# A change to a kernel

A Trainium2 kernel in raw Bass. Each change is traced through the code before it is run; then its result is given, and at the end why.

## The inputs

The reference program's inputs, by name, type and shape:

~~~text
L0_attn_x: float32 [4, 2048, 256]
L0_attn_qkv_w: float32 [256, 768]
L0_attn_qkv_b: float32 [768]
L0_attn_out_w: float32 [256, 256]
L0_attn_out_b: float32 [256]
L0_ffn_gate_w: float32 [16, 256]
L0_ffn_gate_bias: float32 [16]
L0_ffn_w1: float32 [16, 192, 256]
L0_ffn_w2: float32 [16, 256, 192]
L0_ffn_w3: float32 [16, 192, 256]
L0_ffn_ws1: float32 [192, 256]
L0_ffn_ws2: float32 [256, 192]
L0_ffn_ws3: float32 [192, 256]
L0_c: float32 [4, 256]
L0_wmod: float32 [256, 1536]
~~~

## The kernel

This version passes the check below. Parts that the changes do not touch are left out, as marked.

~~~python
from contextlib import ExitStack
import numpy as np
import concourse.bass as bass
from concourse import mybir
F32 = mybir.dt.float32
I32 = mybir.dt.int32
U32 = mybir.dt.uint32
BF16 = mybir.dt.bfloat16
ALU = mybir.AluOpType
ACT = mybir.ActivationFunctionType
AX = mybir.AxisListType
B, T, D, H, HD = 4, 2048, 256, 16, 16
N = B * T
NT = N // 128
E, I, G = 16, 192, 4
NE = E + 1
TOPK = 4
PARTS = 2
FIRST = (0, 32)
TILES = (32, 32)
MT = max(TILES)
NI = tuple(n * TOPK + E - 1 for n in TILES)
BIG = 1e30
EPS = 1e-5
class Queues:
    ENGINES = ("sync", "tensor", "vector", "scalar", "gpsimd")
    def __init__(self, nc, ctx):
        self.nc, self.ctx = nc, ctx
        self.q = {e: [] for e in self.ENGINES}
        self.sem, self.count = {}, {}
    def add(self, engine, fn, after=(), mark=None, dma=False):
        if mark is not None:
            if mark not in self.sem:
                self.sem[mark] = self.ctx.enter_context(self.nc.semaphore(mark))
                self.count[mark] = 0
            self.count[mark] += 16 if dma else 1
        flat = [x for t in after if t is not None for x in ([t] if isinstance(t[0], str) else t)]
        self.q[engine].append((fn, tuple(flat), mark, 16 if dma else 1))
        return None if mark is None else (mark, self.count[mark])
    def everything(self):
        return list(self.count.items())
    def pause(self, engine, tokens):
        self.q[engine].append((None, tuple(tokens), None, 0))
    def play(self, engine, eng):
        seen = {}
        for fn, after, mark, inc in self.q[engine]:
# ... lines 47 to 55 left out
class Arena:
    def __init__(self, nc, start):
        self.nc, self.at, self.n = nc, start, 0
    def __call__(self, name, shape, dt):
        size = int(np.prod(shape[1:])) * (2 if dt == BF16 else 4)
        size = (size + 31) // 32 * 32
        t = self.nc.alloc_sbuf_tensor_at(name, shape, dt, offset=self.at)
        self.at += size
        return t
def program(nc, x, wqk, wv, bqk, bv, wo, ob, gw, gbias, w13, w2, cT, wmod, ropec, ropes, consts, fconst, out):
    def scratch(name, shape, dt=F32):
        return nc.dram_tensor(name, shape, dt, kind="Internal").ap()
    parts_d = scratch("qk_parts", [B, H, 2, 3, HD, T], BF16)
    v_d = scratch("v_rows", [B, 4, 128, T // 128, 68])
# ... lines 70 to 72 left out
    mod_d = scratch("mod_rows", [4, B, D])
# ... lines 74 to 76 left out
    with ExitStack() as ctx:
        Q = Queues(nc, ctx)
        PB = ctx.enter_context(nc.psum_tensor("PB", [128, 8, 512], F32))
        A = Arena(nc, (int(nc.sbuf_base) + 31) // 32 * 32)
        ident = A("ident", [128, 128], F32)
        identb = A("identb", [128, 128], BF16)
        m1 = A("m1", [128, 128], BF16)
        mhalf = A("mhalf", [128, 4], F32)
        mT = A("mT", [128, 4, 4], F32)
        obB = A("obB", [128, 256], F32)
        wo_s = A("wo_s", [128, 4, 256], F32)
        phase_start = A.at
        wm_s = A("wm_s", [128, 2, 1536], F32)
        cT_s = A("cT_s", [128, 2, 4], F32)
        ce = A("ce", [128, 2, 4], F32)
        cd = A("cd", [128, 2, 4], F32)
        cr = A("cr", [128, 2, 4], F32)
        sc = A("sc", [128, 2, 4], F32)
        scb = A("scb", [128, 2, 4, 128], F32)
        cons = A("cons", [128, 2, 128], F32)
        graw = A("graw", [1, 4, 4, 256], F32)
        gneg = A("gneg", [1, 4, 256], F32)
        gsg = A("gsg", [1, 4, 256], F32)
        wqk_s = A("wqk_s", [128, 2, 512], F32)
        wv_s = A("wv_s", [128, 2, 256], F32)
        bqk_s = A("bqk_s", [128, 4], F32)
        bvB = A("bvB", [128, 256], F32)
        rC = A("rC", [128, T], F32)
        rS = A("rS", [128, T], F32)
        xt = A("xt", [128, 2, 4, 256], F32)
        st6 = A("st6", [128, 2, 4, 6], F32)
        mv = A("mv", [128, 2, 4, 2], F32)
        ve = A("ve", [128, 2, 4], F32)
        rstd = A("rstd", [128, 2, 4], F32)
        xn = A("xn", [128, 2, 4, 256], F32)
        hT = A("hT", [128, 2, 2, 512], F32)
        ta = A("ta", [128, 2, 512], F32)
        tb = A("tb", [128, 2, 512], F32)
        r = A("r", [128, 2, 4, 512], F32)
        pe_ = A("pe_", [128, 2, 4, 512], F32)
        pt = A("pt", [128, 2, 3, 4, 512], BF16)
        vst = A("vst", [128, 2, 4, 4, 68], F32)
        def load(dst, src, mark, after=()):
            return Q.add("sync", lambda e: e.dma_start(dst, src), after=after, mark=mark, dma=True)
        load(cT_s[:, :, :], cT, "l_mod")
        load(cons[:, :, :], consts, "l_mod")
        t_mod = load(wm_s[:, :, :], wmod.rearrange("(k p) n -> p k n", p=128), "l_mod")
        xch = x.rearrange("(c t p) d -> c p t d", t=4, p=128)
        x_free = [None, None]
        tx = {}
        def load_x(c):
            tx[c] = load(xt[:, c % 2], xch[c], f"l_x{c % 2}", [x_free[c % 2]])
        load_x(0)
        load_x(1)
        load(wqk_s[:, :, :], wqk.rearrange("(k p) n -> p k n", p=128), "l_w")
        load(wv_s[:, :, :], wv.rearrange("(k p) n -> p k n", p=128), "l_w")
        load(bqk_s[:, :], bqk, "l_w")
        load(bvB[:, :], bv.partition_broadcast(128), "l_w")
        load(obB[:, :], ob.partition_broadcast(128), "l_w")
        load(wo_s[:, :, :], wo, "l_w")
        load(rC[:, :], ropec, "l_w")
        t_w = load(rS[:, :], ropes, "l_w")
        t = Q.add("scalar", lambda e: e.activation(ce[:, :, :], cT_s[:, :, :], ACT.Exp, scale=-1.0),
                  after=[t_mod], mark="c_exp")
        t = Q.add("vector", lambda e: e.tensor_scalar(cd[:, :, :], ce[:, :, :], 1.0, None, ALU.add), after=[t, t_mod], mark="c_v")
        t = Q.add("vector", lambda e: e.reciprocal(cr[:, :, :], cd[:, :, :]), after=[t], mark="c_v")
        t = t_sc = Q.add("vector", lambda e: e.tensor_tensor(sc[:, :, :], cT_s[:, :, :], cr[:, :, :], ALU.mult), after=[t], mark="c_v")
        Q.add("vector", lambda e: e.tensor_copy(ident[:, :], cons[:, 0, :]), mark="c_k")
        Q.add("vector", lambda e: e.tensor_copy(identb[:, :], cons[:, 0, :]), mark="c_k")
        Q.add("vector", lambda e: e.tensor_copy(m1[:, :], cons[:, 1, :]), mark="c_k")
        t_k = Q.add("vector", lambda e: e.memset(mhalf[:, :], -0.5), mark="c_k")
        Q.add("vector", lambda e: e.memset(vst[:, :, :, :, :], 1.0), mark="c_k")
        t_vst = ("c_k", Q.count["c_k"])
        for n, (kind, f) in enumerate([(k, f) for k in (0, 1) for f in (0, 1)]):
            for k in (0, 1):
                col = kind * 256 + f * 128
                t = Q.add("tensor", lambda e, n=n, k=k, col=col: e.matmul(
                    PB[:, 7, 4 * n:4 * n + 4], wm_s[:, k, col:col + 128], sc[:, k, :], start=k == 0, stop=k == 1),
                    after=[t_mod, t_sc], mark="m_mod")
        t = Q.add("vector", lambda e: e.tensor_copy(mT[:, :, :], PB[:, 7, 0:16].rearrange("p (n b) -> p n b", b=4)),
                  after=[t], mark="c_m")
        t_mT = Q.add("vector", lambda e: e.tensor_scalar(mT[:, 2:4, :], mT[:, 2:4, :], 1.0, None, ALU.add), after=[t], mark="c_m")
        t_gate = t_mT
        for n, kind in enumerate((2, 5, 3, 4)):
            for b in range(4):
                for k in (0, 1):
                    t = Q.add("tensor", lambda e, k=k, b=b, kind=kind, n=n: e.matmul(
                        PB[0:1, 3 + b // 2 + 2 * (n % 2), 256 * (b % 2):256 * (b % 2) + 256], sc[:, k, b:b + 1],
                        wm_s[:, k, kind * 256:kind * 256 + 256], start=k == 0, stop=k == 1), after=[t_gate], mark="m_gate")
            src = PB[0:1, 3 + 2 * (n % 2):5 + 2 * (n % 2), :].rearrange("p a (b d) -> p (a b) d", d=256)
            dst = graw[:, n]
            if n == 3:
                t = Q.add("vector", lambda e, dst=dst, src=src: e.tensor_scalar(dst, src, 1.0, None, ALU.add), after=[t], mark="c_g")
            else:
                t = Q.add("vector", lambda e, dst=dst, src=src: e.tensor_copy(dst, src), after=[t], mark="c_g")
            if n < 2:
                t = Q.add("vector", lambda e, dst=dst: e.tensor_scalar(gneg[:, :, :], dst, -1.0, None, ALU.mult), after=[t], mark="c_g")
                t = Q.add("vector", lambda e, dst=dst: e.tensor_scalar(gsg[:, :, :], dst, 0.0, 2.0, ALU.is_ge, ALU.mult), after=[t], mark="c_g")
                t = Q.add("vector", lambda e, dst=dst: e.tensor_tensor(gneg[:, :, :], dst, gneg[:, :, :], ALU.max), after=[t], mark="c_g")
                t = Q.add("vector", lambda e: e.tensor_scalar(gneg[:, :, :], gneg[:, :, :], 0.25, None, ALU.max), after=[t], mark="c_g")
                t = Q.add("vector", lambda e, dst=dst: e.scalar_tensor_tensor(
                    out=dst, in0=gsg[:, :, :], scalar=-1.0, in1=gneg[:, :, :], op0=ALU.add, op1=ALU.mult), after=[t], mark="c_g")
            t_gate = t
        t_modd = Q.add("sync", lambda e: e.dma_start(mod_d.rearrange("(o n) b d -> o n b d", o=1), graw[:, :, :, :]),
                       after=[t], mark="w_mod", dma=True)
        tp_free = [None, None]
        qk_free = [None] * 4
        v_free = [None] * 2
        hT_free = [None, None]
        r_free = [None, None]
        pe_free = [None, None]
        pt_free = [None, None]
        vst_free = [None, None]
        xn_free = [None, None]
        ro = [None, None]
        now = {}
        def p_norm(c):
            s = c % 2
            for i in range(4):
                t = Q.add("vector", lambda e, i=i: e.bn_stats(st6[:, s, i, :], xt[:, s, i, :]), after=[tx[c]], mark="ln")
            for i in range(4):
                t = Q.add("vector", lambda e, i=i: e.bn_aggr(mv[:, s, i, :], st6[:, s, i, :]), after=[t], mark="ln")
            t = Q.add("vector", lambda e: e.tensor_scalar(ve[:, s, :], mv[:, s, :, 1], EPS, None, ALU.add), after=[t], mark="ln")
            now["rs", c] = Q.add("gpsimd", lambda e: e.tensor_tensor(rstd[:, s, :], ve[:, s, :], mhalf[:, :], ALU.pow),
                                 after=[t, t_k], mark="rs")
        def p_rows(c):
            s, b = c % 2, c // 4
            for i in range(4):
                t = Q.add("vector", lambda e, i=i: e.tensor_scalar(
                    xn[:, s, i, :], xt[:, s, i, :], mv[:, s, i, 0:1], rstd[:, s, i:i + 1], ALU.subtract, ALU.mult),
                    after=[now["rs", c], xn_free[s]], mark="xn")
            x_free[s] = t
            if c + 2 < 16:
                load_x(c + 2)
            for f in (0, 1):
                for i in range(4):
                    tt = Q.add("tensor", lambda e, i=i, f=f: e.transpose(
                        PB[:, f, 128 * i:128 * i + 128], xn[:, s, i, 128 * f:128 * f + 128], ident[:, :]),
                        after=[t, t_k, tp_free[f]], mark="tp")
                th = Q.add("scalar", lambda e, f=f: e.activation(
                    hT[:, s, f, :], PB[:, f, :], ACT.Identity, bias=mT[:, f, b:b + 1], scale=mT[:, 2 + f, b:b + 1]),
                    after=[tt, t_mT, hT_free[s]], mark="hT")
                tp_free[f] = th
            xn_free[s] = tt
            now["hT", c] = th
        def p_qkv(c):
            s, b, tok = c % 2, c // 4, (c % 4) * 512
            th = now["hT", c]
            for z in (0, 1):
                tq = []
                for m in (2 * z, 2 * z + 1):
                    for f in (0, 1):
                        t = Q.add("tensor", lambda e, m=m, f=f: e.matmul(
                            PB[:, 2 + m, :], wqk_s[:, f, 128 * m:128 * m + 128], hT[:, s, f, :], start=f == 0, stop=f == 1),
                            after=[th, t_w, qk_free[m], t_gate], mark="qk")
                    tq.append(t)
                lo, hi = 2 + 2 * z, 3 + 2 * z
                C, S = rC[:, tok:tok + 512], rS[:, tok:tok + 512]
                def rot(dst, bank, tab):
                    return lambda e: e.scalar_tensor_tensor(out=dst, in0=PB[:, bank, :], scalar=bqk_s[:, bank - 2:bank - 1],
                                                            in1=tab, op0=ALU.add, op1=ALU.mult)
                for half, (tl, th_, op) in enumerate(((C, S, ALU.subtract), (S, C, ALU.add))):
                    Q.add("vector", rot(ta[:, half], lo, tl), after=[tq[0], ro[half]], mark="rot")
                    t = Q.add("vector", rot(tb[:, half], hi, th_), after=[tq[1]], mark="rot")
                    ro[half] = Q.add("gpsimd", lambda e, half=half, z=z, op=op: e.tensor_tensor(
                        r[:, s, 2 * z + half, :], ta[:, half], tb[:, half], op), after=[t, r_free[s]], mark="rsum")
                qk_free[2 * z] = qk_free[2 * z + 1] = t
            for m in range(2):
                for i in (2 * m, 2 * m + 1):
                    for f in (0, 1):
                        t = Q.add("tensor", lambda e, m=m, i=i, f=f: e.matmul(
                            PB[:, 6 + m, 256 * (i % 2):256 * (i % 2) + 256], hT[:, s, f, 128 * i:128 * i + 128],
                            wv_s[:, f, :], start=f == 0, stop=f == 1), after=[th, v_free[m]], mark="v")
                for i in (2 * m, 2 * m + 1):
                    v_free[m] = Q.add("vector", lambda e, m=m, i=i: e.tensor_tensor(
                        vst[:, s, :, i, :].rearrange("p g (h d) -> p g h d", d=17)[:, :, :, 0:16],
                        PB[:, 6 + m, 256 * (i % 2):256 * (i % 2) + 256].rearrange("p (g h d) -> p g h d", g=4, d=16),
                        bvB[:, :].rearrange("p (g h d) -> p g h d", g=4, d=16), ALU.add),
                        after=[t, vst_free[s], t_w, t_vst], mark="vb")
            hT_free[s] = t
            vst_free[s] = Q.add("sync", lambda e: e.dma_start(
                v_d[b].rearrange("g p t e -> p g t e")[:, :, 4 * (c % 4):4 * (c % 4) + 4, :], vst[:, s]),
                after=[v_free[1]], mark=f"w_v{s}", dma=True)
            now["r", c] = ro[1]
        def p_hi(c):
            s = c % 2
            t = Q.add("scalar", lambda e: e.activation(pt[:, s, 0], r[:, s], ACT.Copy), after=[now["r", c], pt_free[s]], mark="p_hi")
            r_free[s] = now["rest", c] = Q.add("gpsimd", lambda e: e.tensor_tensor(pe_[:, s], r[:, s], pt[:, s, 0], ALU.subtract),
                                               after=[t, pe_free[s]], mark="p_rest")
        def p_lo(c):
            s, b, tok = c % 2, c // 4, (c % 4) * 512
            t = Q.add("scalar", lambda e: e.activation(pt[:, s, 1], pe_[:, s], ACT.Copy), after=[now["rest", c]], mark="p_mid")
            t = pe_free[s] = Q.add("vector", lambda e: e.tensor_tensor(pt[:, s, 2], pe_[:, s], pt[:, s, 1], ALU.subtract),
                                   after=[t], mark="p_lo")
            for z in (0, 1):
                for k in range(3):
                    for half in (0, 1):
                        dst = parts_d[b, :, z, k, 8 * half:8 * half + 8, tok:tok + 512]
                        pt_free[s] = Q.add("sync", lambda e, k=k, z=z, half=half, dst=dst: e.dma_start(
                            dst, pt[:, s, k, 2 * z + half, :]), after=[t], mark=f"w_p{s}", dma=True)
        stages = ((p_rows, 1), (p_qkv, 2), (p_lo, 4), (p_hi, 3), (p_norm, 0))
        for it in range(16 + 4):
            for stage, d in stages:
                if 0 <= it - d < 16:
                    stage(it - d)
        done_p = Q.everything()
        A.at = phase_start
        L = A("L", [128, NT, 16], F32)
# ... lines 285 to 289 left out
        FC = MT + NI[0] + 1 + 1 + 2 * E
# ... lines 291 to 295 left out
        mx = A("mx", [128, 4, 16, 4], F32)
        nm = A("nm", [128, 4, 16], F32)
        nh = A("nh", [16, 2, 2, 128], BF16)
        XI = 5
# ... lines 300 to 309 left out
        R = {n: A(n, [128, MT, 16], F32) for n in ("sg", "sb_", "rk", "cm", "sa")}
# ... lines 311 to 318 left out
        ON = A("ON", [128, 4, T], F32)
        qo_at = A.at
        QO = A("QO", [98, 3, 4, T], BF16)
        ko_at = A.at
        KO = A("KO", [98, 3, 4, T], BF16)
        v_at = A.at
        V = A("V", [128, 2, 16, 68], F32)
        NP = 5
        P = A("P", [128, NP, 2, 512], F32)
        for e in Q.ENGINES:
            Q.pause(e, done_p)
        t_mx = Q.add("vector", lambda e: e.memset(mx[:, :, :, :], -3.0e38), mark="a_mx")
        t_ones = Q.add("gpsimd", lambda e: e.memset(KO[96:98, :, :, :], 1.0), mark="a_ones")
        t_o0 = Q.add("vector", lambda e: e.memset(PB[:, 7, :], 0.0), mark="a_o0")
        Q.pause("vector", [t_mx, t_o0])
        def load_g(g, after):
            b, h0, s = g // 4, 4 * (g % 4), (g + 2) % 3
            for dst, z, plan in ((QO, 0, ((0, 0, 3), (48, 0, 2), (80, 0, 1))),
                                 (KO, 1, ((0, 0, 1), (16, 0, 1), (32, 0, 1), (48, 1, 1), (64, 1, 1), (80, 2, 1)))):
                for row, k, n in plan:
                    t = load(dst[row:row + 16 * n, s], parts_d[b, h0:h0 + 4, z, k:k + n].rearrange("h k d t -> (k d) h t"), f"l_g{s}", after)
            return t
        def load_v(g, after):
            return load(V[:, g % 2], v_d[g // 4, g % 4], f"l_v{g % 2}", after)
        units = [0]
        unit_read = []
        unit_banks = [4, 5, 6]
# ... lines 346 to 358 left out
        loaded = {}
# ... lines 360 to 376 left out
                            now["mx"] = Q.add("vector", lambda e: e.tensor_reduce(
                                mx[:, j, t, kc:kc + 1], PB[:, bank, 0:n], AX.X, ALU.max), after=[tk], mark="mx")
# ... lines 379 to 381 left out
                    now["nm"] = Q.add("vector", lambda e: e.tensor_reduce(nm[:, j, :], mx[:, j], AX.X, ALU.max, negate=True),
                                      after=[now["mx"]], mark="nm")
# ... lines 384 to 398 left out
        on_tok = {}
# ... lines 400 to 596 left out
        for g in range(3):
# ... lines 598 to 603 left out
        def load_w13(part):
            lo, hi = part
            for f in (0, 1):
                t_ew["w13"] = load(W13[f][:, lo:hi], w13[f, :, lo:hi], "l_ew", [done_g[14]])
        for emit in max_units(0):
            emit()
# ... lines 610 to 778 left out
        def drain(f):
            for _ in f:
                pass
# ... lines 782 to 800 left out
        A.at = qo_at + NE * 2 * I * 4
        W2 = [A("W20", [128, NE, 256], F32)]
        GB = A("GB", [128, 4, 256], F32)
        assert A.at <= ko_at
        A.at = ko_at + NE * 2 * I * 4
# ... lines 806 to 809 left out
        A.at = v_at
# ... lines 811 to 814 left out
        XS = 6
        xs = A("xs", [128, XS, 256], F32)
        yg = A("yg", [128, 2, 4, 256], F32)
        A.at = on_at
# ... lines 819 to 822 left out
        for lo, hi in ((0, 6), (6, 12), (12, NE)):
# ... lines 824 to 855 left out
        RB = 8
# ... lines 857 to 951 left out
        count = [0]
# ... lines 953 to 993 left out
        def _(eng):
            Q.play("sync", eng)
# ... lines 996 to 1000 left out
        def _(eng):
            Q.play("vector", eng)
        @block.scalar
        def _(eng):
            Q.play("scalar", eng)
        @block.gpsimd
        def _(eng):
            Q.play("gpsimd", eng)
def tables():
# ... lines 1010 to 1014 left out
    cons = np.zeros((128, 2, 128), np.float32)
# ... lines 1016 to 1024 left out
    return np.ascontiguousarray(np.tile(c, (16, 1))), np.ascontiguousarray(np.tile(s, (16, 1))), cons, fcon
def kernel(L0_attn_x, L0_attn_qkv_w, L0_attn_qkv_b, L0_attn_out_w, L0_attn_out_b, L0_ffn_gate_w, L0_ffn_gate_bias,
# ... lines 1027 to 1030 left out
    qkv_w, qkv_b = np.asarray(L0_attn_qkv_w), np.asarray(L0_attn_qkv_b)
    head = np.arange(H)[:, None] * HD
    cols = [(z * D + head + 2 * np.arange(8)[None, :] + o).reshape(-1) for z in (0, 1) for o in (0, 1)]
    wo = np.zeros((4, 4, 32, D), np.float32)
    wo[:, :, 0:HD, :] = np.asarray(L0_attn_out_w).reshape(4, 4, HD, D)
    w1 = np.concatenate([np.asarray(L0_ffn_w1), np.asarray(L0_ffn_ws1)[None]], 0)
# ... lines 1037 to 1039 left out
    ropec, ropes, cons, fcon = tables()
    arrays = {
# ... lines 1042 to 1045 left out
        "bv": a(qkv_b[2 * D:]),
# ... lines 1047 to 1060 left out
    args = {n: nc.dram_tensor(f"in_{n}", v.shape, mybir.dt.from_np(v.dtype), kind="ExternalInput").ap()
            for n, v in arrays.items()}
    args["out"] = nc.dram_tensor("out_0", (N, D), F32, kind="ExternalOutput").ap()
# ... lines 1064 to 1067 left out
~~~

## The check

Each version is built for the chip and then run in the instruction-level simulator with its race detector on. The run must end, and the outputs must be finite and agree with the reference within bounds. A version can fail by a data race, a semaphore race, a deadlock, NaN or inf, wrong values, a read of memory that it has not written, or a refusal by the build. The simulator fills memory that was never written with NaN and refuses most reads of bytes that still belong to an earlier tile. The race detector takes semaphore waits and drains, with what follows from them, as order. Queue order serves between TensorE's matmuls and transposes, except in the row-tile case below; on another engine it does not order a compute instruction's write after an earlier compute instruction's read, whatever the distance. It also counts as data races, when nothing orders them, two engines on one PSUM bank and 32-partition quadrant, reads included; two matmuls from different row tiles of one tiling mode into one bank and quadrant; and two Pool instructions in which different Q7 cores both read or both write the same 16 partitions, the cores being counted from each operand's start partition. A wait on an engine's compute instruction covers its earlier compute instructions. Most reads of SBUF or PSUM bytes last written under another tensor's name are refused, padding included.

## Change 1, to the kernel above

~~~diff
--- before.py
+++ after.py
@@ -54,11 +54,11 @@
             if mark is not None:
                 ins.then_inc(self.sem[mark], inc)
 class Arena:
-    def __init__(self, nc, start):
-        self.nc, self.at, self.n = nc, start, 0
+    def __init__(self, nc, at, end=None):
+        self.nc, self.at, self.end = nc, at, end
     def __call__(self, name, shape, dt):
-        size = int(np.prod(shape[1:])) * (2 if dt == BF16 else 4)
-        size = (size + 31) // 32 * 32
+        size = (int(np.prod(shape[1:])) * (2 if dt == BF16 else 4) + 31) // 32 * 32
+        assert self.end is None or self.at + size <= self.end, name
         t = self.nc.alloc_sbuf_tensor_at(name, shape, dt, offset=self.at)
         self.at += size
         return t
@@ -85,202 +85,10 @@
         mT = A("mT", [128, 4, 4], F32)
         obB = A("obB", [128, 256], F32)
         wo_s = A("wo_s", [128, 4, 256], F32)
-        phase_start = A.at
-        wm_s = A("wm_s", [128, 2, 1536], F32)
-        cT_s = A("cT_s", [128, 2, 4], F32)
-        ce = A("ce", [128, 2, 4], F32)
-        cd = A("cd", [128, 2, 4], F32)
-        cr = A("cr", [128, 2, 4], F32)
-        sc = A("sc", [128, 2, 4], F32)
-        scb = A("scb", [128, 2, 4, 128], F32)
-        cons = A("cons", [128, 2, 128], F32)
-        graw = A("graw", [1, 4, 4, 256], F32)
-        gneg = A("gneg", [1, 4, 256], F32)
-        gsg = A("gsg", [1, 4, 256], F32)
-        wqk_s = A("wqk_s", [128, 2, 512], F32)
-        wv_s = A("wv_s", [128, 2, 256], F32)
-        bqk_s = A("bqk_s", [128, 4], F32)
-        bvB = A("bvB", [128, 256], F32)
-        rC = A("rC", [128, T], F32)
-        rS = A("rS", [128, T], F32)
-        xt = A("xt", [128, 2, 4, 256], F32)
-        st6 = A("st6", [128, 2, 4, 6], F32)
-        mv = A("mv", [128, 2, 4, 2], F32)
-        ve = A("ve", [128, 2, 4], F32)
-        rstd = A("rstd", [128, 2, 4], F32)
-        xn = A("xn", [128, 2, 4, 256], F32)
-        hT = A("hT", [128, 2, 2, 512], F32)
-        ta = A("ta", [128, 2, 512], F32)
-        tb = A("tb", [128, 2, 512], F32)
-        r = A("r", [128, 2, 4, 512], F32)
-        pe_ = A("pe_", [128, 2, 4, 512], F32)
-        pt = A("pt", [128, 2, 3, 4, 512], BF16)
-        vst = A("vst", [128, 2, 4, 4, 68], F32)
-        def load(dst, src, mark, after=()):
-            return Q.add("sync", lambda e: e.dma_start(dst, src), after=after, mark=mark, dma=True)
-        load(cT_s[:, :, :], cT, "l_mod")
-        load(cons[:, :, :], consts, "l_mod")
-        t_mod = load(wm_s[:, :, :], wmod.rearrange("(k p) n -> p k n", p=128), "l_mod")
-        xch = x.rearrange("(c t p) d -> c p t d", t=4, p=128)
-        x_free = [None, None]
-        tx = {}
-        def load_x(c):
-            tx[c] = load(xt[:, c % 2], xch[c], f"l_x{c % 2}", [x_free[c % 2]])
-        load_x(0)
-        load_x(1)
-        load(wqk_s[:, :, :], wqk.rearrange("(k p) n -> p k n", p=128), "l_w")
-        load(wv_s[:, :, :], wv.rearrange("(k p) n -> p k n", p=128), "l_w")
-        load(bqk_s[:, :], bqk, "l_w")
-        load(bvB[:, :], bv.partition_broadcast(128), "l_w")
-        load(obB[:, :], ob.partition_broadcast(128), "l_w")
-        load(wo_s[:, :, :], wo, "l_w")
-        load(rC[:, :], ropec, "l_w")
-        t_w = load(rS[:, :], ropes, "l_w")
-        t = Q.add("scalar", lambda e: e.activation(ce[:, :, :], cT_s[:, :, :], ACT.Exp, scale=-1.0),
-                  after=[t_mod], mark="c_exp")
-        t = Q.add("vector", lambda e: e.tensor_scalar(cd[:, :, :], ce[:, :, :], 1.0, None, ALU.add), after=[t, t_mod], mark="c_v")
-        t = Q.add("vector", lambda e: e.reciprocal(cr[:, :, :], cd[:, :, :]), after=[t], mark="c_v")
-        t = t_sc = Q.add("vector", lambda e: e.tensor_tensor(sc[:, :, :], cT_s[:, :, :], cr[:, :, :], ALU.mult), after=[t], mark="c_v")
-        Q.add("vector", lambda e: e.tensor_copy(ident[:, :], cons[:, 0, :]), mark="c_k")
-        Q.add("vector", lambda e: e.tensor_copy(identb[:, :], cons[:, 0, :]), mark="c_k")
-        Q.add("vector", lambda e: e.tensor_copy(m1[:, :], cons[:, 1, :]), mark="c_k")
-        t_k = Q.add("vector", lambda e: e.memset(mhalf[:, :], -0.5), mark="c_k")
-        Q.add("vector", lambda e: e.memset(vst[:, :, :, :, :], 1.0), mark="c_k")
-        t_vst = ("c_k", Q.count["c_k"])
-        for n, (kind, f) in enumerate([(k, f) for k in (0, 1) for f in (0, 1)]):
-            for k in (0, 1):
-                col = kind * 256 + f * 128
-                t = Q.add("tensor", lambda e, n=n, k=k, col=col: e.matmul(
-                    PB[:, 7, 4 * n:4 * n + 4], wm_s[:, k, col:col + 128], sc[:, k, :], start=k == 0, stop=k == 1),
-                    after=[t_mod, t_sc], mark="m_mod")
-        t = Q.add("vector", lambda e: e.tensor_copy(mT[:, :, :], PB[:, 7, 0:16].rearrange("p (n b) -> p n b", b=4)),
-                  after=[t], mark="c_m")
-        t_mT = Q.add("vector", lambda e: e.tensor_scalar(mT[:, 2:4, :], mT[:, 2:4, :], 1.0, None, ALU.add), after=[t], mark="c_m")
-        t_gate = t_mT
-        for n, kind in enumerate((2, 5, 3, 4)):
-            for b in range(4):
-                for k in (0, 1):
-                    t = Q.add("tensor", lambda e, k=k, b=b, kind=kind, n=n: e.matmul(
-                        PB[0:1, 3 + b // 2 + 2 * (n % 2), 256 * (b % 2):256 * (b % 2) + 256], sc[:, k, b:b + 1],
-                        wm_s[:, k, kind * 256:kind * 256 + 256], start=k == 0, stop=k == 1), after=[t_gate], mark="m_gate")
-            src = PB[0:1, 3 + 2 * (n % 2):5 + 2 * (n % 2), :].rearrange("p a (b d) -> p (a b) d", d=256)
-            dst = graw[:, n]
-            if n == 3:
-                t = Q.add("vector", lambda e, dst=dst, src=src: e.tensor_scalar(dst, src, 1.0, None, ALU.add), after=[t], mark="c_g")
-            else:
-                t = Q.add("vector", lambda e, dst=dst, src=src: e.tensor_copy(dst, src), after=[t], mark="c_g")
-            if n < 2:
-                t = Q.add("vector", lambda e, dst=dst: e.tensor_scalar(gneg[:, :, :], dst, -1.0, None, ALU.mult), after=[t], mark="c_g")
-                t = Q.add("vector", lambda e, dst=dst: e.tensor_scalar(gsg[:, :, :], dst, 0.0, 2.0, ALU.is_ge, ALU.mult), after=[t], mark="c_g")
-                t = Q.add("vector", lambda e, dst=dst: e.tensor_tensor(gneg[:, :, :], dst, gneg[:, :, :], ALU.max), after=[t], mark="c_g")
-                t = Q.add("vector", lambda e: e.tensor_scalar(gneg[:, :, :], gneg[:, :, :], 0.25, None, ALU.max), after=[t], mark="c_g")
-                t = Q.add("vector", lambda e, dst=dst: e.scalar_tensor_tensor(
-                    out=dst, in0=gsg[:, :, :], scalar=-1.0, in1=gneg[:, :, :], op0=ALU.add, op1=ALU.mult), after=[t], mark="c_g")
-            t_gate = t
-        t_modd = Q.add("sync", lambda e: e.dma_start(mod_d.rearrange("(o n) b d -> o n b d", o=1), graw[:, :, :, :]),
-                       after=[t], mark="w_mod", dma=True)
-        tp_free = [None, None]
-        qk_free = [None] * 4
-        v_free = [None] * 2
-        hT_free = [None, None]
-        r_free = [None, None]
-        pe_free = [None, None]
-        pt_free = [None, None]
-        vst_free = [None, None]
-        xn_free = [None, None]
-        ro = [None, None]
-        now = {}
-        def p_norm(c):
-            s = c % 2
-            for i in range(4):
-                t = Q.add("vector", lambda e, i=i: e.bn_stats(st6[:, s, i, :], xt[:, s, i, :]), after=[tx[c]], mark="ln")
-            for i in range(4):
-                t = Q.add("vector", lambda e, i=i: e.bn_aggr(mv[:, s, i, :], st6[:, s, i, :]), after=[t], mark="ln")
-            t = Q.add("vector", lambda e: e.tensor_scalar(ve[:, s, :], mv[:, s, :, 1], EPS, None, ALU.add), after=[t], mark="ln")
-            now["rs", c] = Q.add("gpsimd", lambda e: e.tensor_tensor(rstd[:, s, :], ve[:, s, :], mhalf[:, :], ALU.pow),
-                                 after=[t, t_k], mark="rs")
-        def p_rows(c):
-            s, b = c % 2, c // 4
-            for i in range(4):
-                t = Q.add("vector", lambda e, i=i: e.tensor_scalar(
-                    xn[:, s, i, :], xt[:, s, i, :], mv[:, s, i, 0:1], rstd[:, s, i:i + 1], ALU.subtract, ALU.mult),
-                    after=[now["rs", c], xn_free[s]], mark="xn")
-            x_free[s] = t
-            if c + 2 < 16:
-                load_x(c + 2)
-            for f in (0, 1):
-                for i in range(4):
-                    tt = Q.add("tensor", lambda e, i=i, f=f: e.transpose(
-                        PB[:, f, 128 * i:128 * i + 128], xn[:, s, i, 128 * f:128 * f + 128], ident[:, :]),
-                        after=[t, t_k, tp_free[f]], mark="tp")
-                th = Q.add("scalar", lambda e, f=f: e.activation(
-                    hT[:, s, f, :], PB[:, f, :], ACT.Identity, bias=mT[:, f, b:b + 1], scale=mT[:, 2 + f, b:b + 1]),
-                    after=[tt, t_mT, hT_free[s]], mark="hT")
-                tp_free[f] = th
-            xn_free[s] = tt
-            now["hT", c] = th
-        def p_qkv(c):
-            s, b, tok = c % 2, c // 4, (c % 4) * 512
-            th = now["hT", c]
-            for z in (0, 1):
-                tq = []
-                for m in (2 * z, 2 * z + 1):
-                    for f in (0, 1):
-                        t = Q.add("tensor", lambda e, m=m, f=f: e.matmul(
-                            PB[:, 2 + m, :], wqk_s[:, f, 128 * m:128 * m + 128], hT[:, s, f, :], start=f == 0, stop=f == 1),
-                            after=[th, t_w, qk_free[m], t_gate], mark="qk")
-                    tq.append(t)
-                lo, hi = 2 + 2 * z, 3 + 2 * z
-                C, S = rC[:, tok:tok + 512], rS[:, tok:tok + 512]
-                def rot(dst, bank, tab):
-                    return lambda e: e.scalar_tensor_tensor(out=dst, in0=PB[:, bank, :], scalar=bqk_s[:, bank - 2:bank - 1],
-                                                            in1=tab, op0=ALU.add, op1=ALU.mult)
-                for half, (tl, th_, op) in enumerate(((C, S, ALU.subtract), (S, C, ALU.add))):
-                    Q.add("vector", rot(ta[:, half], lo, tl), after=[tq[0], ro[half]], mark="rot")
-                    t = Q.add("vector", rot(tb[:, half], hi, th_), after=[tq[1]], mark="rot")
-                    ro[half] = Q.add("gpsimd", lambda e, half=half, z=z, op=op: e.tensor_tensor(
-                        r[:, s, 2 * z + half, :], ta[:, half], tb[:, half], op), after=[t, r_free[s]], mark="rsum")
-                qk_free[2 * z] = qk_free[2 * z + 1] = t
-            for m in range(2):
-                for i in (2 * m, 2 * m + 1):
-                    for f in (0, 1):
-                        t = Q.add("tensor", lambda e, m=m, i=i, f=f: e.matmul(
-                            PB[:, 6 + m, 256 * (i % 2):256 * (i % 2) + 256], hT[:, s, f, 128 * i:128 * i + 128],
-                            wv_s[:, f, :], start=f == 0, stop=f == 1), after=[th, v_free[m]], mark="v")
-                for i in (2 * m, 2 * m + 1):
-                    v_free[m] = Q.add("vector", lambda e, m=m, i=i: e.tensor_tensor(
-                        vst[:, s, :, i, :].rearrange("p g (h d) -> p g h d", d=17)[:, :, :, 0:16],
-                        PB[:, 6 + m, 256 * (i % 2):256 * (i % 2) + 256].rearrange("p (g h d) -> p g h d", g=4, d=16),
-                        bvB[:, :].rearrange("p (g h d) -> p g h d", g=4, d=16), ALU.add),
-                        after=[t, vst_free[s], t_w, t_vst], mark="vb")
-            hT_free[s] = t
-            vst_free[s] = Q.add("sync", lambda e: e.dma_start(
-                v_d[b].rearrange("g p t e -> p g t e")[:, :, 4 * (c % 4):4 * (c % 4) + 4, :], vst[:, s]),
-                after=[v_free[1]], mark=f"w_v{s}", dma=True)
-            now["r", c] = ro[1]
-        def p_hi(c):
-            s = c % 2
-            t = Q.add("scalar", lambda e: e.activation(pt[:, s, 0], r[:, s], ACT.Copy), after=[now["r", c], pt_free[s]], mark="p_hi")
-            r_free[s] = now["rest", c] = Q.add("gpsimd", lambda e: e.tensor_tensor(pe_[:, s], r[:, s], pt[:, s, 0], ALU.subtract),
-                                               after=[t, pe_free[s]], mark="p_rest")
-        def p_lo(c):
-            s, b, tok = c % 2, c // 4, (c % 4) * 512
-            t = Q.add("scalar", lambda e: e.activation(pt[:, s, 1], pe_[:, s], ACT.Copy), after=[now["rest", c]], mark="p_mid")
-            t = pe_free[s] = Q.add("vector", lambda e: e.tensor_tensor(pt[:, s, 2], pe_[:, s], pt[:, s, 1], ALU.subtract),
-                                   after=[t], mark="p_lo")
-            for z in (0, 1):
-                for k in range(3):
-                    for half in (0, 1):
-                        dst = parts_d[b, :, z, k, 8 * half:8 * half + 8, tok:tok + 512]
-                        pt_free[s] = Q.add("sync", lambda e, k=k, z=z, half=half, dst=dst: e.dma_start(
-                            dst, pt[:, s, k, 2 * z + half, :]), after=[t], mark=f"w_p{s}", dma=True)
-        stages = ((p_rows, 1), (p_qkv, 2), (p_lo, 4), (p_hi, 3), (p_norm, 0))
-        for it in range(16 + 4):
-            for stage, d in stages:
-                if 0 <= it - d < 16:
-                    stage(it - d)
-        done_p = Q.everything()
-        A.at = phase_start
+        mx = A("mx", [128, 4, 16, 4], F32)
+        nm = A("nm", [128, 4, 16], F32)
+        nh = A("nh", [16, 2, 2, 128], BF16)
+        nh_end = A.at
         L = A("L", [128, NT, 16], F32)
         sidu = A("sidu", [128, NT, 4], U32)
         wts = A("wts", [128, NT, 4], F32)
@@ -293,9 +101,6 @@
         d16 = A("d16", [128, 2, 16], F32)
         r16 = A("r16", [128, 2, 16], F32)
         rden = A("rden", [128, 2, 512], F32)
-        mx = A("mx", [128, 4, 16, 4], F32)
-        nm = A("nm", [128, 4, 16], F32)
-        nh = A("nh", [16, 2, 2, 128], BF16)
         XI = 5
         xin = A("xin", [128, XI, 256], F32)
         xo = A("xo", [128, 2, 256], F32)
@@ -325,12 +130,10 @@
         V = A("V", [128, 2, 16, 68], F32)
         NP = 5
         P = A("P", [128, NP, 2, 512], F32)
-        for e in Q.ENGINES:
-            Q.pause(e, done_p)
-        t_mx = Q.add("vector", lambda e: e.memset(mx[:, :, :, :], -3.0e38), mark="a_mx")
-        t_ones = Q.add("gpsimd", lambda e: e.memset(KO[96:98, :, :, :], 1.0), mark="a_ones")
-        t_o0 = Q.add("vector", lambda e: e.memset(PB[:, 7, :], 0.0), mark="a_o0")
-        Q.pause("vector", [t_mx, t_o0])
+        assert A.at <= int(nc.sbuf_usable_end)
+        def load(dst, src, mark, after=()):
+            return Q.add("sync", lambda e: e.dma_start(dst, src), after=after, mark=mark, dma=True)
+        now = {}
         def load_g(g, after):
             b, h0, s = g // 4, 4 * (g % 4), (g + 2) % 3
             for dst, z, plan in ((QO, 0, ((0, 0, 3), (48, 0, 2), (80, 0, 1))),
@@ -342,7 +145,7 @@
             return load(V[:, g % 2], v_d[g // 4, g % 4], f"l_v{g % 2}", after)
         units = [0]
         unit_read = []
-        unit_banks = [4, 5, 6]
+        unit_banks = [1, 7]
         bank7 = [None]
         def unit_bank():
             u = units[0]
@@ -396,6 +199,254 @@
                             QO[96 + k:97 + k, s, j, :].rearrange("o (t q) -> o t q", q=128),
                             nh[:, j % 2, k, :]), after=[tk, loaded[g]], mark=f"w_nm{j}", dma=True)
                 yield turn
+        set2 = 2 * 4 * T * 2
+        pools = [Arena(nc, nh_end, qo_at + set2), Arena(nc, qo_at + 3 * set2 // 2, ko_at + set2),
+                 Arena(nc, ko_at + 3 * set2 // 2, int(nc.sbuf_usable_end))]
+        def A_(name, shape, dt):
+            size = (int(np.prod(shape[1:])) * (2 if dt == BF16 else 4) + 31) // 32 * 32
+            pool = next(p for p in pools if p.at + size <= p.end)
+            return pool(name, shape, dt)
+        wm_s = A_("wm_s", [128, 2, 1536], F32)
+        cT_s = A_("cT_s", [128, 2, 4], F32)
+        ce = A_("ce", [128, 2, 4], F32)
+        cd = A_("cd", [128, 2, 4], F32)
+        cr = A_("cr", [128, 2, 4], F32)
+        sc = A_("sc", [128, 2, 4], F32)
+        cons = A_("cons", [128, 2, 128], F32)
+        graw = A_("graw", [4, 4, 256], F32)
+        gneg = A_("gneg", [4, 2, 256], F32)
+        gsg = A_("gsg", [4, 2, 256], F32)
+        wqk_s = A_("wqk_s", [128, 2, 512], F32)
+        wv_s = A_("wv_s", [128, 2, 256], F32)
+        bqk_s = A_("bqk_s", [128, 4], F32)
+        bv_s = A_("bv_s", [128, 4], F32)
+        bvB = A_("bvB", [128, 4, 128], F32)
+        pt = A_("pt", [128, 2, 3, 4, 512], BF16)
+        r = A_("r", [128, 2, 4, 512], F32)
+        pe_ = A_("pe_", [128, 2, 4, 512], F32)
+        rC = A_("rC", [128, T], F32)
+        rS = A_("rS", [128, T], F32)
+        xt = A_("xt", [128, 2, 4, 256], F32)
+        xn = A_("xn", [128, 2, 4, 256], F32)
+        hT = A_("hT", [128, 2, 2, 512], F32)
+        ta = A_("ta", [128, 2, 512], F32)
+        tb = A_("tb", [128, 2, 512], F32)
+        vst = A_("vst", [128, 2, 4, 4, 68], F32)
+        st6 = A_("st6", [128, 2, 4, 6], F32)
+        mv = A_("mv", [128, 2, 4, 2], F32)
+        ve = A_("ve", [128, 2, 4], F32)
+        rstd = A_("rstd", [128, 2, 4], F32)
+        xch = x.rearrange("(c t p) d -> c p t d", t=4, p=128)
+        x_free = [None, None]
+        tx = {}
+        def load_x(c):
+            tx[c] = load(xt[:, c % 2], xch[c], f"l_x{c % 2}", [x_free[c % 2]])
+        load(cT_s[:, :, :], cT, "l_mod")
+        t_cons = load(cons[:, :, :], consts, "l_mod")
+        load_x(0)
+        t_wm = load(wm_s[:, :, :], wmod.rearrange("(k p) n -> p k n", p=128), "l_wm")
+        load_x(1)
+        load(wqk_s[:, :, :], wqk.rearrange("(k p) n -> p k n", p=128), "l_w")
+        load(wv_s[:, :, :], wv.rearrange("(k p) n -> p k n", p=128), "l_w")
+        load(bqk_s[:, :], bqk, "l_w")
+        load(rC[:, :], ropec, "l_w")
+        t_w = load(rS[:, :], ropes, "l_w")
+        load(bv_s[:, :], bv, "l_o")
+        load(obB[:, :], ob.partition_broadcast(128), "l_o")
+        t_o = load(wo_s[:, :, :], wo, "l_o")
+        t = Q.add("scalar", lambda e: e.activation(ce[:, :, :], cT_s[:, :, :], ACT.Exp, scale=-1.0),
+                  after=[t_cons], mark="c_exp")
+        t = Q.add("vector", lambda e: e.tensor_scalar(cd[:, :, :], ce[:, :, :], 1.0, None, ALU.add), after=[t, t_cons], mark="c_v")
+        t = Q.add("vector", lambda e: e.reciprocal(cr[:, :, :], cd[:, :, :]), after=[t], mark="c_v")
+        t_sc = Q.add("vector", lambda e: e.tensor_tensor(sc[:, :, :], cT_s[:, :, :], cr[:, :, :], ALU.mult), after=[t], mark="c_v")
+        Q.add("vector", lambda e: e.tensor_copy(ident[:, :], cons[:, 0, :]), mark="c_k")
+        Q.add("vector", lambda e: e.tensor_copy(identb[:, :], cons[:, 0, :]), mark="c_k")
+        Q.add("vector", lambda e: e.tensor_copy(m1[:, :], cons[:, 1, :]), mark="c_k")
+        t_mx = Q.add("vector", lambda e: e.memset(mx[:, :, :, :], -3.0e38), mark="c_k")
+        t_k = Q.add("vector", lambda e: e.memset(mhalf[:, :], -0.5), mark="c_k")
+        Q.pause("vector", [t_mx])
+        t_vst = Q.add("gpsimd", lambda e: e.memset(vst[:, :, :, :, :], 1.0), mark="c_p")
+        t_ones = Q.add("gpsimd", lambda e: e.memset(KO[96:98, 2, :, :], 1.0), after=[t_vst], mark="c_p")
+        Q.pause("gpsimd", [t_ones])
+        def p_mod():
+            for n, (kind, f) in enumerate([(k, f) for k in (0, 1) for f in (0, 1)]):
+                for k in (0, 1):
+                    col = kind * 256 + f * 128
+                    t = Q.add("tensor", lambda e, n=n, k=k, col=col: e.matmul(
+                        PB[:, 7, 4 * n:4 * n + 4], wm_s[:, k, col:col + 128], sc[:, k, :], start=k == 0, stop=k == 1),
+                        after=[t_wm, t_sc], mark="m_mod")
+            t = Q.add("vector", lambda e: e.tensor_copy(mT[:, :, :], PB[:, 7, 0:16].rearrange("p (n b) -> p n b", b=4)),
+                      after=[t], mark="c_m")
+            return Q.add("vector", lambda e: e.tensor_scalar(mT[:, 2:4, :], mT[:, 2:4, :], 1.0, None, ALU.add), after=[t], mark="c_m")
+        def p_gates():
+            for n, kind in enumerate((2, 5, 3, 4)):
+                for k in (0, 1):
+                    t = Q.add("tensor", lambda e, k=k, kind=kind, n=n: e.matmul(
+                        PB[0:4, 1 + 5 * (n // 2), 256 * (n % 2):256 * (n % 2) + 256], sc[:, k, :],
+                        wm_s[:, k, kind * 256:kind * 256 + 256], start=k == 0, stop=k == 1), mark="m_gate")
+            gate, two = graw[:, 0:2, :], PB[0:4, 6, :].rearrange("p (n d) -> p n d", d=256)
+            t = Q.add("vector", lambda e: e.tensor_copy(gate, PB[0:4, 1, :].rearrange("p (n d) -> p n d", d=256)), after=[t], mark="c_g")
+            Q.add("vector", lambda e: e.tensor_copy(graw[:, 2, :], two[:, 0, :]), mark="c_g")
+            Q.add("vector", lambda e: e.tensor_scalar(graw[:, 3, :], two[:, 1, :], 1.0, None, ALU.add), mark="c_g")
+            t = Q.add("vector", lambda e: e.tensor_scalar(gneg[:, :, :], gate, -1.0, None, ALU.mult), after=[t], mark="c_g")
+            Q.add("vector", lambda e: e.tensor_scalar(gsg[:, :, :], gate, 0.0, 2.0, ALU.is_ge, ALU.mult), mark="c_g")
+            t = Q.add("vector", lambda e: e.tensor_tensor(gneg[:, :, :], gate, gneg[:, :, :], ALU.max), after=[t], mark="c_g")
+            t = Q.add("vector", lambda e: e.tensor_scalar(gneg[:, :, :], gneg[:, :, :], 0.25, None, ALU.max), after=[t], mark="c_g")
+            t = Q.add("vector", lambda e: e.scalar_tensor_tensor(
+                out=gate, in0=gsg[:, :, :], scalar=-1.0, in1=gneg[:, :, :], op0=ALU.add, op1=ALU.mult), after=[t], mark="c_g")
+            Q.add("sync", lambda e: e.dma_start(mod_d.rearrange("n b d -> b n d"), graw[:, :, :]), after=[t], mark="w_mod", dma=True)
+            tb_ = Q.add("gpsimd", lambda e: e.tensor_copy(bvB[:, :, :], bv_s[:, :].unsqueeze(2).broadcast_to([128, 4, 128])),
+                        after=[t_o], mark="c_b")
+            for gi in range(4):
+                to = Q.add("tensor", lambda e, gi=gi: e.matmul(PB[:, 7, 256:512], bvB[:, gi, :], wo_s[:, gi, :],
+                                                               start=gi == 0, stop=gi == 3), after=[tb_, t_mT], mark="m_bv")
+            to = Q.add("vector", lambda e: e.tensor_tensor(obB[:, :], obB[:, :], PB[:, 7, 256:512], ALU.add), after=[to], mark="c_ob")
+            unit_read.extend([t, to])
+            units[0] = 2
+            v_free[0] = t
+        tp_free = [None]
+        qk_free = [None] * 4
+        v_free = [None]
+        hT_free = [None, None]
+        r_free = [None, None]
+        pe_free = [None, None]
+        pt_free = [None, None]
+        vst_free = [None, None]
+        xn_free = [None, None]
+        ro = [None, None]
+        def p_norm(c):
+            s = c % 2
+            for i in range(4):
+                t = Q.add("vector", lambda e, i=i: e.bn_stats(st6[:, s, i, :], xt[:, s, i, :]), after=[tx[c]], mark="ln")
+            for i in range(4):
+                t = Q.add("vector", lambda e, i=i: e.bn_aggr(mv[:, s, i, :], st6[:, s, i, :]), after=[t], mark="ln")
+            t = Q.add("vector", lambda e: e.tensor_scalar(ve[:, s, :], mv[:, s, :, 1], EPS, None, ALU.add), after=[t], mark="ln")
+            now["rs", c] = Q.add("gpsimd", lambda e: e.tensor_tensor(rstd[:, s, :], ve[:, s, :], mhalf[:, :], ALU.pow),
+                                 after=[t, t_k], mark="rs")
+        def p_rows(c):
+            s = c % 2
+            for i in range(4):
+                t = Q.add("vector", lambda e, i=i: e.tensor_scalar(
+                    xn[:, s, i, :], xt[:, s, i, :], mv[:, s, i, 0:1], rstd[:, s, i:i + 1], ALU.subtract, ALU.mult),
+                    after=[now["rs", c], xn_free[s]], mark="xn")
+            x_free[s] = now["xn", c] = t
+            if c + 2 < 16:
+                load_x(c + 2)
+        def p_turn(c, f):
+            s, b = c % 2, c // 4
+            for i in range(4):
+                tt = Q.add("tensor", lambda e, i=i: e.transpose(
+                    PB[:, 0, 128 * i:128 * i + 128], xn[:, s, i, 128 * f:128 * f + 128], ident[:, :]),
+                    after=[now["xn", c], t_k, tp_free[0]], mark="tp")
+            tp_free[0] = now["hT", c] = Q.add("scalar", lambda e: e.activation(
+                hT[:, s, f, :], PB[:, 0, :], ACT.Identity, bias=mT[:, f, b:b + 1], scale=mT[:, 2 + f, b:b + 1]),
+                after=[tt, t_mT, hT_free[s]], mark="hT")
+            xn_free[s] = tt
+        def p_qkv(c, between):
+            s, b, tok = c % 2, c // 4, (c % 4) * 512
+            th = now["hT", c]
+            C, S = rC[:, tok:tok + 512], rS[:, tok:tok + 512]
+            def rot(dst, bank, tab):
+                return lambda e: e.scalar_tensor_tensor(out=dst, in0=PB[:, bank, :], scalar=bqk_s[:, bank - 2:bank - 1],
+                                                        in1=tab, op0=ALU.add, op1=ALU.mult)
+            for z in (0, 1):
+                tq = []
+                for m in (2 * z, 2 * z + 1):
+                    for f in (0, 1):
+                        t = Q.add("tensor", lambda e, m=m, f=f: e.matmul(
+                            PB[:, 2 + m, :], wqk_s[:, f, 128 * m:128 * m + 128], hT[:, s, f, :], start=f == 0, stop=f == 1),
+                            after=[th, t_w, qk_free[m]], mark="qk")
+                    tq.append(t)
+                    between(4 * z + m % 2)
+                lo, hi = 2 + 2 * z, 3 + 2 * z
+                for half, (tl, th_, op) in enumerate(((C, S, ALU.subtract), (S, C, ALU.add))):
+                    Q.add("vector", rot(ta[:, half], lo, tl), after=[tq[0], ro[half]], mark="rot")
+                    t = Q.add("vector", rot(tb[:, half], hi, th_), after=[tq[1]], mark="rot")
+                    ro[half] = Q.add("gpsimd", lambda e, half=half, z=z, op=op: e.tensor_tensor(
+                        r[:, s, 2 * z + half, :], ta[:, half], tb[:, half], op), after=[t, r_free[s]], mark="rsum")
+                    if half == 0:
+                        between(4 * z + 2)
+                qk_free[2 * z] = qk_free[2 * z + 1] = t
+                for i in (2 * z, 2 * z + 1):
+                    for f in (0, 1):
+                        t = Q.add("tensor", lambda e, i=i, f=f: e.matmul(
+                            PB[:, 6, 256 * (i % 2):256 * (i % 2) + 256], hT[:, s, f, 128 * i:128 * i + 128],
+                            wv_s[:, f, :], start=f == 0, stop=f == 1), after=[th, v_free[0]], mark="v")
+                for i in (2 * z, 2 * z + 1):
+                    v_free[0] = Q.add("scalar", lambda e, i=i: e.activation(
+                        vst[:, s, :, i, :].rearrange("p g (h d) -> p g h d", d=17)[:, :, :, 0:16],
+                        PB[:, 6, 256 * (i % 2):256 * (i % 2) + 256].rearrange("p (g h d) -> p g h d", g=4, d=16), ACT.Copy),
+                        after=[t, vst_free[s], t_vst], mark="vb")
+                between(4 * z + 3)
+            hT_free[s] = t
+            vst_free[s] = Q.add("sync", lambda e: e.dma_start(
+                v_d[b].rearrange("g p t e -> p g t e")[:, :, 4 * (c % 4):4 * (c % 4) + 4, :], vst[:, s]),
+                after=[v_free[0]], mark=f"w_v{s}", dma=True)
+            now["r", c] = ro[1]
+        def p_hi(c):
+            s = c % 2
+            t = Q.add("scalar", lambda e: e.activation(pt[:, s, 0], r[:, s], ACT.Copy), after=[now["r", c], pt_free[s]], mark="p_hi")
+            r_free[s] = now["rest", c] = Q.add("gpsimd", lambda e: e.tensor_tensor(pe_[:, s], r[:, s], pt[:, s, 0], ALU.subtract),
+                                               after=[t, pe_free[s]], mark="p_rest")
+        def p_lo(c):
+            s, b, tok = c % 2, c // 4, (c % 4) * 512
+            t = Q.add("scalar", lambda e: e.activation(pt[:, s, 1], pe_[:, s], ACT.Copy), after=[now["rest", c]], mark="p_mid")
+            eng = "vector" if c < OWN else "gpsimd"
+            t = pe_free[s] = Q.add(eng, lambda e: e.tensor_tensor(pt[:, s, 2], pe_[:, s], pt[:, s, 1], ALU.subtract),
+                                   after=[t], mark=f"p_lo_{eng}")
+            for z in (0, 1):
+                for k in range(3):
+                    for half in (0, 1):
+                        dst = parts_d[b, :, z, k, 8 * half:8 * half + 8, tok:tok + 512]
+                        pt_free[s] = Q.add("sync", lambda e, k=k, z=z, half=half, dst=dst: e.dma_start(
+                            dst, pt[:, s, k, 2 * z + half, :]), after=[t], mark=f"w_p{s}", dma=True)
+        OWN = 5
+        p_norm(0)
+        t_mT = p_mod()
+        first = []
+        steps = [0]
+        def fill(it):
+            if first:
+                steps[0] += 1
+                while mu0 and len(mu0) > first[0] - min(first[0], first[0] * steps[0] // 82):
+                    mu0.pop(0)()
+        mu0 = []
+        for it in range(1, 16 + 4):
+            if it - 1 < 16:
+                p_rows(it - 1)
+                p_turn(it - 1, 0)
+                if it < 16:
+                    p_norm(it)
+            if it == 1:
+                p_gates()
+            if 0 <= it - 2 < 16:
+                def between(k, it=it):
+                    if k == 0 and it - 1 < 16:
+                        p_turn(it - 1, 1)
+                    fill(it)
+                p_qkv(it - 2, between)
+            else:
+                if it - 1 < 16:
+                    p_turn(it - 1, 1)
+                for _ in range(4):
+                    fill(it)
+            if 0 <= it - 3 < 16:
+                p_hi(it - 3)
+            if 0 <= it - 4 < 16:
+                p_lo(it - 4)
+            if it == 4 + 3:
+                loaded[0] = load_g(0, pt_free)
+                mu0.extend(max_units(0))
+                first.append(len(mu0))
+        while mu0:
+            mu0.pop(0)()
+        done_p = Q.everything()
+        for e in Q.ENGINES:
+            Q.pause(e, done_p)
+        t_ones = Q.add("gpsimd", lambda e: e.memset(KO[96:98, 0:2, :, :], 1.0), mark="a_ones")
+        t_o0 = Q.add("vector", lambda e: e.memset(PB[:, 7, :], 0.0), mark="a_o0")
+        Q.pause("vector", [t_o0])
+        unit_banks[:] = [4, 5, 6]
         on_tok = {}
         proj_tok = {}
         xin_free = [None] * XI
@@ -594,7 +645,7 @@
                     loaded_v[g + 1] = load_v(g + 1, [done_g[g - 1]] if g > 0 else [])
                 if g == 15 and 9 <= i < 9 + 3 * len(w_parts) and i % 3 == 0:
                     load_w13(w_parts[(i - 9) // 3])
-        for g in range(3):
+        for g in (1, 2):
             loaded[g] = load_g(g, [])
         loaded_v[0] = load_v(0, [])
         W13 = [nc.alloc_sbuf_tensor_at(f"W13{f}", [128, NE, 2 * I], F32, offset=at) for f, at in ((0, qo_at), (1, ko_at))]
@@ -605,8 +656,6 @@
             lo, hi = part
             for f in (0, 1):
                 t_ew["w13"] = load(W13[f][:, lo:hi], w13[f, :, lo:hi], "l_ew", [done_g[14]])
-        for emit in max_units(0):
-            emit()
         ready = {}
         t_tail = {}
         hs_free = [None] * 3
@@ -1033,6 +1082,8 @@
     cols = [(z * D + head + 2 * np.arange(8)[None, :] + o).reshape(-1) for z in (0, 1) for o in (0, 1)]
     wo = np.zeros((4, 4, 32, D), np.float32)
     wo[:, :, 0:HD, :] = np.asarray(L0_attn_out_w).reshape(4, 4, HD, D)
+    bv = np.zeros((4, 4, 32), np.float32)
+    bv[:, :, 0:HD] = qkv_b[2 * D:].reshape(4, 4, HD)
     w1 = np.concatenate([np.asarray(L0_ffn_w1), np.asarray(L0_ffn_ws1)[None]], 0)
     w3 = np.concatenate([np.asarray(L0_ffn_w3), np.asarray(L0_ffn_ws3)[None]], 0)
     w2 = np.concatenate([np.asarray(L0_ffn_w2), np.asarray(L0_ffn_ws2)[None]], 0)
@@ -1043,7 +1094,7 @@
         "wqk": a(qkv_w[:, np.concatenate(cols)]),
         "wv": a(qkv_w[:, 2 * D:]),
         "bqk": a(np.stack([qkv_b[c] for c in cols], 1)),
-        "bv": a(qkv_b[2 * D:]),
+        "bv": a(bv.reshape(4, 128).T),
         "wo": a(wo.reshape(4, 128, D).transpose(1, 0, 2)),
         "ob": a(np.asarray(L0_attn_out_b)),
         "gw": a(np.asarray(L0_ffn_gate_w).T),
~~~

### Trace

1. Hunks in order.
- `Arena` gains `end` and an assert.
- The phase-1 block is removed from the top; `mx`, `nm`, `nh` move up beside `wo_s`, and `nh_end` is recorded.
- The old `mx`, `nm`, `nh` allocations go.
- The `done_p` pauses and the `a_mx`, `a_ones`, `a_o0` memsets leave this place; `load` and `now` move here.
- `unit_banks` becomes `[1, 7]`.
- Phase 1 is re-added: three pools that avoid half of slot 2 of `QO` and `KO`; new semaphores `l_wm`, `l_o`, `c_p`, `c_b`, `m_bv`, `c_ob`, `p_lo_*`; gates in banks 1 and 6; bias fold in bank 7; transposes in bank 0; V in bank 6; `load_g(0)` and `max_units(0)` interleaved; barrier; `unit_banks[:] = [4, 5, 6]`.
- The later `load_g` loop covers only g = 1, 2.
- The later `max_units(0)` call goes.
- The host pads `bv` to [128, 4].

2. Pool bounds. One slot of `QO` is 4·2048·2 = 16384 bytes per partition, three slots are 49152. `set2 = 2*4*T*2` = 32768 is the start of slot 2. `3 * set2 // 2` = 49152 is the end of `QO`. Pool 1 ends at `qo_at + set2`; pool 2 runs from `ko_at` to `ko_at + 32768`; pool 3 starts at the end of `KO`. So step 1 needs a correction: the whole of slot 2 is kept free, not half. `load_g(0)` uses s = (0+2)%3 = 2, which matches. The sizes in pool 1 are partly left out, so the total cannot be formed.

3. Aliasing by name. `ident` to `nh` lie below `nh_end` and are not overlaid. Phase-1 tensors overlay `L`, `ON`, slots 0 and 1, `V`. `KO[96:98, 0:2]` is set after the `done_p` pauses, and `KO[96:98, 2]` early through `t_ones`. Whether `max_units` touches anything in the overlaid range, or waits on the early `t_ones`, lies in lines left out.

4. Load semaphores. `l_mod` carries two DMAs, `t_cons` = 32. `l_wm` carries one, 16. `l_w` has five, `t_w` = 80. `l_o` has three, `t_o` = 48. Each wait is for the full count. The copies from `cons` follow `after=[t, t_cons]` on the vector queue, which holds that queue until the data has landed.

5. `p_mod`. Four groups write `PB[:, 7, 0:16]` one after another; each is closed before the next `start`. The `mT` copy waits on `m_mod` = 8. `t_mT` is assigned before `p_turn` and `p_gates` are called, so the name resolves.

6. Trip it = 1 order: `p_rows(0)`, `p_turn(0,0)`, `p_norm(1)`, `p_gates()`, then `p_turn(0,1)`. The `m_gate` matmuls have no `after`, but earlier `m_mod` matmuls on the tensor queue waited on `t_wm` and `t_sc`. Banks: 1 + 5·(n//2) gives 1, 1, 6, 6, unused before. The first copy waits on `m_gate` = 8, and the two later reads of bank 6 are issued behind that wait. `c_g` counts: copy 1, `graw[:,2]` 2, `graw[:,3]` 3, `gneg` 4 (waits 1), `gsg` 5, max 6 (waits 4), max 7 (waits 6), final 8 (waits 7, covering `gsg` at 5 and the reads of `gate`). The `mod_d` store waits 8 and covers all.

7. Bias fold. `m_bv` waits on `tb_` and `t_mT`, so bank 7 is no longer being read. `obB` add waits `m_bv` = 4, which follows `c_b`, which follows `t_o`; the `obB` load is covered by that chain. Bank 7's read is recorded in `unit_read`, bank 1's likewise, with `units[0] = 2`. `bvB[p, gi, :]` holds `bv[gi*128+p]` on every column, matching the `wo_s` layout with zero padding. Folding is exact if softmax rows sum to one. `v_free[0] = t` holds the first V matmul off bank 6 until `c_g` = 8.

8. Bank 0. Each `p_turn` transpose waits on `tp_free[0]`, the previous `hT` activation. Tensor order at it = 2: `p_turn(1,0)`, qk m=0 of chunk 0, `p_turn(1,1)`. `th = now["hT", c]` is read at the start of `p_qkv(c)`, after `p_turn(c,1)` of the previous trip, so it names the f = 1 write. `hT_free[s]` for chunk c−2 was set on trip c, and `p_turn(c,0)` runs on trip c+1; it is current.

9. `xn` and `xt`. `p_rows(c)` on trip c+1 waits `xn_free[s]`, set by `p_turn(c-2,1)` on trip c−1. `load_x(c+2)` waits `x_free[s]`, a vector token covering the earlier `bn_stats`. `p_norm(it)` rewrites `mv[:, s]` after `tx[c]`, which follows `xn` of c−2. These close.

10. V path. Scalar evacuates bank 6; both activations wait on the last V matmul `t`, and the next pair waits `v_free[0]`. `vst_free[s]` and `t_vst` are waited. A strided 4-D fp32 Copy from PSUM to SBUF is legal for ScalarE.

11. The order of `p_hi` and `p_lo` was swapped: `p_hi(it-3)` now precedes `p_lo(it-4)`. Does slot reuse hold? `p_hi(c)` runs on trip c+3; `p_lo(c-2)` ran on trip c+2, so `pt_free[s]` and `pe_free[s]` are current. `p_qkv(c)` on trip c+2 waits `r_free[s]` from `p_hi(c-2)` on trip c+1. `p_mid` writes `pt[:, s, 1]` behind `p_hi`, which waited `pt_free[s]`. For c ≥ 5 the subtraction moves to gpsimd: all operands are in SBUF on 128 partitions from partition 0, it waits `p_mid`, and the next `p_rest` waits its token.

12. Early Pool memsets. `t_ones` waits `t_vst`, and `Q.pause("gpsimd", [t_ones])` precedes all later Pool work, so the instruction starting at partition 96 never overlaps one counted from partition 0. After the barrier the second `KO[96:98, 0:2]` memset has no pause behind it, and its neighbours on gpsimd are left out.

13. `load_g(0, pt_free)` on trip 7. `p_lo(3)` has just run. `w_p0` holds chunks 0 and 2: 2·12·16 = 384; `w_p1` holds chunks 1 and 3: 384. Both are full counts, as no later store on them has been issued, and batch 0 is complete. The list is flattened at `add` time. Later `w_p0` stores of chunk 4 come after these waits on the sync queue and after `p_hi(4)`, which waited 384. `l_g2` takes nine DMAs.

14. `fill`. Trips 8 to 17 give 8 calls each, 80; trips 18 and 19 give 4 each, 88 in all, past 82, so the list drains. Could an interleaved unit block a queue in a cycle? Every token waited on is issued earlier in program order, so no cycle forms. Units use banks 1 and 7, apart from banks 0 and 2 to 6. The first `mx` write follows `Q.pause("vector", [t_mx])`. The transposes that fill `nh`, and the bank they use, are left out.

15. After the barrier `PB[:, 7, :]` is zeroed on vector behind `done_p`, which covers every unit. Stale `unit_read` tokens are already met. `load_g(1)`, `load_g(2)` and `load_v(0)` follow the sync pause and rewrite the overlaid bytes under their own names.

16. Weighing. No printed line shows a fault. The riskiest new accesses are the interleaved `max_units(0)` reads of slot 2 and banks 1 and 7, closed by `load_g(0, pt_free)` and `unit_read.extend([t, to])`. The residual risks are space in the pools and a bank clash in the unseen unit code. A pass is the likeliest result.

Verdict before the run: it passes the check (chance of passing: 62 in 100).

### Result

The version passed the check.

## Why change 1 passed

A near version failed with a data race:

~~~text
RaceCondition: Serialization hazard (Pool instruction with Q7 core 0 writing SBUF partitions 96-111 then Pool instruction with Q7 core 6 writing SBUF partitions 96-111): the earlier instruction is Pool instruction #6 and engine Pool is only synchronized with Pool instructions through #5 when the current instruction issues; two Q7 cores both reading, or both writing, the same 16 SBUF partitions at the same time can corrupt data and hang the Pool engine (seen on trn2 hardware). Make the Pool engine wait for the earlier instruction's completion before it issues the current one.
Earlier instruction:
[cut]
~~~

From that version to this one:

~~~diff
--- before.py
+++ after.py
@@ -268,4 +268,5 @@
         t_vst = Q.add("gpsimd", lambda e: e.memset(vst[:, :, :, :, :], 1.0), mark="c_p")
         t_ones = Q.add("gpsimd", lambda e: e.memset(KO[96:98, 2, :, :], 1.0), after=[t_vst], mark="c_p")
+        Q.pause("gpsimd", [t_ones])
         def p_mod():
             for n, (kind, f) in enumerate([(k, f) for k in (0, 1) for f in (0, 1)]):
~~~

The most fragile place is the early memset `KO[96:98, 2, :, :]`, which the change moved into phase 1 on the Pool queue. The rule comes from the message and the check: Q7 cores are counted from the operand's start partition, and two different cores writing the same 16 partitions at once is a hazard. The memset starts at partition 96, so core 0 serves 96-111. An operand starting at partition 0 gives 96-111 to core 6 (6·16 = 96). The Trainium skill's "GPSIMD Engine Reference" states that consecutive Pool instructions are no barrier between cores.

The memset is fenced on both sides. `after=[t_vst]` keeps it behind the `vst` memset. `Q.pause("gpsimd", [t_ones])` holds all later Pool work until `c_p` reaches 2.

The near version lacks only that pause. Its message names core 0, then core 6, writing 96-111, with Pool synchronized through #5 only. Instruction #6 is likely the `KO` memset. The later one is likely the `rstd` write of `p_norm(0)`, the next Pool instruction, whose `after=[t, t_k]` holds vector tokens only.

In the original kernel the memset stood behind the `done_p` pauses; what ordered its later neighbours there is left out. The hazard is real on trn2, and the simulator pass settles nothing about the chip.

The trace in hindsight. Step 12 decided it: it named `after=[t_vst]` and the pause as the lines separating the partition-96 memset from Pool work counted from partition 0. Step 1's "avoid half of slot 2" is false: all 16384 bytes (49152 − 32768) are spared, as step 2 corrected. The counts in steps 4, 6, 13 and 14 recount correctly (32, 16, 80, 48; 8; 384; 88). Steps 2, 3, 7, 12, 14 and 15 rested on left-out lines, step 7 also on softmax rows summing to one. The pass settles, for the simulator, pool space, banks 1 and 7, the bias fold's values and the unpaused second memset.

To carry over. When a Pool instruction whose operand starts at a nonzero partition is moved among Pool instructions that start at partition 0, check for a completion wait both before it and after it, since queue order does not separate the Q7 cores.
